# A change to a kernel

A Trainium2 kernel in raw Bass. Each change is traced through the code before it is run; then its result is given, and at the end why.

## The inputs

The reference program's inputs, by name, type and shape:

~~~text
x: float32 [6250, 128]
src: int32 [106250]
dst: int32 [106250]
edge_type_4: int32 [106250]
edge_weight: float32 [106250]
L0_gnn_W: float32 [128, 128]
L0_gnn_b: float32 [128]
L1_gnn_W1: float32 [4, 256, 128]
L1_gnn_b1: float32 [4, 128]
L1_gnn_W2: float32 [4, 128, 128]
L1_gnn_b2: float32 [4, 128]
L1_gnn_W_ih: float32 [384, 128]
L1_gnn_W_hh: float32 [384, 128]
L1_gnn_b_ih: float32 [384]
L1_gnn_b_hh: float32 [384]
~~~

## The kernel

This version passes the check below. Parts that the changes do not touch are left out, as marked.

~~~python
from contextlib import ExitStack
import math
import numpy as np
import concourse.bass as bass
from concourse import mybir
from concourse.alu_op_type import AluOpType as ALU
F32 = mybir.dt.float32
BF16 = mybir.dt.bfloat16
I32 = mybir.dt.int32
U8 = mybir.dt.uint8
ACT = mybir.ActivationFunctionType
AX = mybir.AxisListType.X
P = 128
WIN = 32
GT = 4
# ... lines 16 to 19 left out
CW = 125
# ... lines 21 to 24 left out
def gnn_program(nc, x, src, dst, etype, eweight, W0, b0, W1, b1, W2, b2, Wih, Whh, bih, bhh, out):
    N, D = x.shape
    E = src.shape[0]
    T = W1.shape[0]
    KEYS = WIN * T
    NCH = N // CW
# ... lines 31 to 37 left out
    NPAD = NW * WIN
# ... lines 39 to 42 left out
    TO = NBLK * PR
    OCT = TO * P
    HROWS, SG, DROP = 18, 2, 25
    OW = OCT // SG
    SEG = OW + DROP
# ... lines 48 to 53 left out
    EC = HROWS * TO
    NTF = (NR - 1) * TO + (SG - 1) * OW // P + -(-TAIL // P)
# ... lines 56 to 63 left out
    def first_past(c, tiles, count):
        return next((k for k in range(count) if progress(k * tiles) >= (c + 1) * CW), count)
# ... lines 66 to 69 left out
    h_tab = nc.dram_tensor("h_tab", [NCH * P, CW], F32).ap()
    c_tab = nc.dram_tensor("c_tab", [NCH * T, CW], F32).ap()
    key_tab = nc.dram_tensor("key_tab", [FT * P], BF16).ap()
    base_tab = nc.dram_tensor("base_tab", [NR * (NBLK + 1)], I32).ap()
    a_tab = nc.dram_tensor("a_tab", [NCH * P, CW], F32).ap()
    p_rows = p_tab.rearrange("n (t d) -> (n t) d", t=T)
    q_rows = q_tab.rearrange("n (t d) -> (n t) d", t=T)
    with ExitStack() as ctx:
# ... lines 78 to 81 left out
        FW = D + 2 * T + 2
        xs = sb("xs", [P, NCH + 1, FW])
        accs = sb("accs", [P, NPAD * T])
# ... lines 85 to 114 left out
        a_in = sb("a_in", [P, 2, CW])
# ... lines 116 to 121 left out
        ident = sb("ident", [P, P])
# ... lines 123 to 127 left out
        w2 = sb("w2", [P, T, D])
        b2s = sb("b2s", [T, D])
        wih = sb("wih", [P, 3, D])
        whh = sb("whh", [P, 3, D])
        b1r = sb("b1r", [P, T * D])
        bg = sb("bg", [P, 6])
        brz = sb("brz", [P, 2])
# ... lines 135 to 151 left out
        st = sb("st", [P, 3, T * D])
        h1b = sb("h1b", [P, 3, CW])
# ... lines 154 to 175 left out
        cntb = sb("cntb", [T + 1, 2, CW])
        g_cnt = cntb[:, 0, :]
        NGRP = -(-NTF // GT)
        R0, R1 = 6, 12
        HR = 4
        NPAIR = NCH // 2
# ... lines 182 to 249 left out
        pb = [ctx.enter_context(nc.psum_tensor(f"bank{i}", [P, 512], F32)) for i in range(8)]
# ... lines 251 to 266 left out
        s_g0 = [[sem(f"s_gather0_{q}_{h}") for h in range(2)] for q in range(R0)]
# ... lines 268 to 272 left out
        s_ld = [sem(f"s_ld{q}") for q in range(3)]
        s_q = [sem(f"s_qwin{q}") for q in range(NG)]
        class Steps:
            def __init__(self, key, names, ahead=1):
                self.sem, self.names, self.m, self.ahead = s[key], names.split(), len(names.split()), ahead
# ... lines 278 to 306 left out
        def load_first(eng, ap, to, ev):
            eng.dma_start(to[0:HROWS, :, :], segments(ap, 0, HROWS)).then_inc(s[ev], 16)
        def load_most(eng, ap, to, ev):
            eng.dma_start(to[HROWS:LR, :, :], segments(ap, HROWS, LR)).then_inc(s[ev], 16)
        def load_last(eng, ap, to, pads, ev):
            eng.wait_ge(s["pads"], pads)
            eng.dma_start(to[LR:NR - 1, :, :], segments(ap, LR, NR - 1)).then_inc(s[ev], 16)
            eng.dma_start(to[NR - 1:NR, 0, :], ap[E - LASTE:E - LASTE + SEG1].rearrange("(a e) -> a e", a=1)).then_inc(s[ev], 16)
            eng.dma_start(to[NR - 1:NR, SG - 1, 0:TAIL], ap[E - TAIL:E].rearrange("(a e) -> a e", a=1)).then_inc(s[ev], 16)
# ... lines 316 to 365 left out
        def sp_weights(eng):
            for to, ap in ((w1a, W1[:, 0:D, :].rearrange("t f g -> f t g")), (w1b, W1[:, D:2 * D, :].rearrange("t f g -> f t g")),
                           (w2, W2.rearrange("t f g -> f t g"))):
                eng.dma_start(to[:, :, :], ap).then_inc(s["w12_in"], 16)
            eng.dma_start(b2s[:, :], b2).then_inc(s["w12_in"], 16)
# ... lines 371 to 376 left out
        def sp_x(eng):
# ... lines 378 to 384 left out
            for a, b in PIECES:
                for h in HALVES:
                    eng.dma_start(xs[h, a:b, 0:D], x_mod[h, a:b, :]).then_inc(s["x_again"], 16)
        def act_prologue(eng):
# ... lines 389 to 392 left out
            def ld(to, ap):
                eng.dma_start(to, ap).then_inc(s["wload"], 16)
# ... lines 395 to 402 left out
        def act_weights(eng):
# ... lines 404 to 406 left out
            eng.activation(bg[:, :], pb[3][:, 384:390], ACT.Copy).then_inc(s["sets"], 1)
# ... lines 408 to 422 left out
        def act_early(eng, n):
            to = (src_t[:, 0:EC], word_t[:, 0:EC], w2_t[:, 0:EC, 0])[n]
            eng.wait_ge(s["preT"], n + 1)
            eng.activation(early_columns(to), pb[EARLY_BANK[n]][:, 0:EC].rearrange("e (k p) -> e k p", k=TO), ACT.Copy).then_inc(s["preC"], 1)
# ... lines 427 to 438 left out
        def act_root(eng, b, here):
            cols = slice(*here)
            eng.wait_ge(s["stats0"], 3 * b + 1)
            eng.activation(sd0[:, cols], var0[:, cols], ACT.Sqrt).then_inc(s["sqrt0"], 1)
        def act_edges(eng, arrays):
            for n in arrays:
                to = (src_t, typ_g, rel_g, w_g, src4_t, key_t)[n]
# ... lines 446 to 454 left out
        def act_wrap(eng, to, copied):
            eng.wait_ge(s["g_preC"], copied)
            eng.activation(to[:, NT:], to[:, 0:UT], ACT.Copy).then_inc(s["wrap"], 1)
        def pe_prologue(eng):
# ... lines 459 to 464 left out
            eng.transpose(pb[2][:, 0:D], w_raw[:, 0, :], ident[:, :]).then_inc(s["w0_in"], 1)
# ... lines 466 to 491 left out
        def pe_weights(eng):
# ... lines 493 to 497 left out
            eng.transpose(pb[3][:, 384:390], bg_raw, ident[0:6, 0:6]).then_inc(s["wT"], 1)
# ... lines 499 to 543 left out
        def pool_sums(eng):
            eng.memset(xs[:, :, :], 0.0).then_inc(s["xs_pad"], 1)
        in_order = [0]
        def seq(eng, ins):
            in_order[0] += 1
            ins.then_inc(s["step"], 1)
            eng.wait_ge(s["step"], in_order[0])
# ... lines 551 to 609 left out
        def dve_octets(eng):
# ... lines 611 to 613 left out
            eng.tensor_scalar(oct_d[0:NR, 0:NR], ident[0:NR, 0:NR], oct_n[:, 3:4], None, ALU.mult).then_inc(s["oct"], 1)
# ... lines 615 to 649 left out
        def dve_move(eng, k):
            d = 1 << k
            to, by = slice(0, SEG - d), slice(d, SEG)
            old, new = pack_r[k % 2], pack_r[1 - k % 2]
# ... lines 654 to 660 left out
        def dve_moved(eng):
            cols = slice(0, OW)
# ... lines 663 to 728 left out
        def dve_variance(eng, here):
            cols = slice(*here)
# ... lines 731 to 738 left out
        def dve_scales(eng, b, here):
            cols = slice(*here)
# ... lines 741 to 809 left out
        def layer(eng, step, chunk, sweep_start=None, sweep_end=None):
# ... lines 811 to 836 left out
        def pairs_in(eng, key, g, back=0, p=0):
            eng.wait_ge(s[key], g.pair + (RING * GP - back * GP + p))
        def bases(eng, pair, many, top=LASTB):
            _, v = nc.values_load_multi_w_load_instructions(
# ... lines 841 to 843 left out
        def first_rownos(eng, layer_no, table, ev):
            eng.tensor_copy(rowno[:, layer_no, :], table[:, 0:UT]).then_inc(s[ev], NG)
        def next_rownos(eng, layer_no, table, ev, g):
            eng.tensor_copy(rowno[:, layer_no, g.slot * GT:(g.slot + 1) * GT],
                            table[:, bass.ds(g.col + UT, GT)]).then_inc(s[ev], 1)
        def sums_in(eng, key, pairs):
            eng.wait_ge(s[key], pairs + RING * GP)
        def l0_pool(eng):
# ... lines 852 to 859 left out
            eng.memset(accs[:, 0:A0], 0.0).then_inc(s["zero"], 1)
# ... lines 861 to 869 left out
        def l0_dve(eng):
# ... lines 871 to 877 left out
            def hots(g):
                cols = bass.ds(g.col, GT)
# ... lines 880 to 909 left out
            def chunk(c, pairs, k):
                xc = xs[0:CW, bass.ds(c, 1), 0:D].rearrange("p a d -> p (a d)")
                if k == 0:
                    MP.wait(eng, "agg", c)
# ... lines 914 to 919 left out
                if k == 3:
                    MP.wait(eng, "q", c)
                    eng.wait_ge(s["st_q"], c * 16 + 16)
                    MD.done(eng.tensor_tensor(st[0:CW, 2, :], pb[5][0:CW, :], b1r[0:CW, :], ALU.add))
            layer(eng, step, chunk, sweep_start, sweep_end)
        def l0_act(eng):
            h0_stored(eng)
            eng.wait_ge(s["g_preT"], 6)
            eng.activation(accs[:, A0:], nought[:, :].to_broadcast([P, NPAD * T - A0]), ACT.Copy).then_inc(s["zeroed"], 1)
            MA.start(eng)
            def chunk(c, pairs, k):
                cols = bass.ds(c * CW, CW)
                if k == 0:
                    sums_in(eng, "acc0", pairs)
                    eng.wait_ge(s["st_c"], c * 16 + 16)
                    MP.wait(eng, "agg", c, 1)
                    MA.done(eng.activation(st[:, 0, 0:CW], acc0[:, cols], ACT.Copy))
                    MA.done(eng.activation(g_cnt[:, :], cnt[:, cols], ACT.Copy))
                if k == 1:
                    MD.wait(eng, "x1", c)
                    MA.done(eng.activation(xs[0:CW, bass.ds(c, 1), 0:D].rearrange("p a d -> p (a d)"), x1s, ACT.Copy))
# ... lines 941 to 945 left out
                if k == 2:
                    MP.wait(eng, "p", c)
                    eng.wait_ge(s["st_p"], c * 16 + 16)
                    MA.done(eng.activation(st[0:CW, 1, :], pb[7][0:CW, :], ACT.Copy))
                if k == 3:
                    eng.activation(acc0[:, cols], nought[:, :].to_broadcast([P, CW]), ACT.Copy)
                    MA.done(eng.activation(cnt[:, cols], nought[0:T + 1, :].to_broadcast([T + 1, CW]), ACT.Copy))
            layer(eng, lambda *a: None, chunk)
        def l0_pe(eng):
# ... lines 955 to 976 left out
            def chunk(c, pairs, k):
                if k == 0:
                    MA.wait(eng, "cnt", c)
                    MD.wait(eng, "x1", c, 1)
                    MP.done(eng.transpose(pb[6][0:CW, 0:D], st[:, 0, 0:CW], ident[:, :]))
                if k == 2:
                    MD.wait(eng, "h", c)
                    MA.wait(eng, "hT", c, 1)
                    MP.done(eng.transpose(pb[6][:, 256:256 + CW], st[0:CW, 0, P:2 * P], ident[0:CW, 0:CW]))
# ... lines 986 to 994 left out
        def l0_sp(eng):
            def store(kind, to, ap):
                eng.dma_start(to, ap).then_inc(s["st_" + kind], 16)
            def chunk(c, pairs, k):
                if k == 0:
                    MA.wait(eng, "cnt", c)
                    store("c", c_tab[bass.ds(c * T, T), :], g_cnt[0:T, :])
                if k == 1:
                    MA.wait(eng, "hT", c)
                    store("h", h_tab[bass.ds(c * P, P), :], h1s[:, :])
                if k == 2:
                    MA.wait(eng, "p", c)
                    store("p", p_tab[bass.ds(c * CW, CW), :], st[0:CW, 1, :])
                if k == 3:
                    MD.wait(eng, "q", c)
                    store("q", q_tab[bass.ds(c * CW, CW), :], st[0:CW, 2, :])
            layer(eng, lambda *a: None, chunk)
        ALL_STORED = 16 + 16 * NCH
        def l1_pool(eng):
# ... lines 1014 to 1023 left out
            def step(j, n, q, w, left):
                g = Group(j, n, q)
                eng.wait_ge(s["idx1"], g.gi + 1)
                eng.wait_ge(*grp("sum1", g, NG))
# ... lines 1028 to 1033 left out
        def l1_sp(eng):
            for k in ("st_p", "st_q", "st_h", "st_c"):
                eng.wait_ge(s[k], ALL_STORED)
            def chunk(c, pairs, k):
                if k == 0:
                    UD.wait(eng, "diff", c, 1)
                    eng.dma_start(h1s[:, :], h_tab[bass.ds(c * P, P), :]).then_inc(s["upd_ld"], 16)
                    eng.dma_start(g_cnt[0:T, :], c_tab[bass.ds(c * T, T), :]).then_inc(s["upd_ld"], 16)
                if k == NG - 1:
                    UD.wait(eng, "out", c)
                    eng.dma_start(out[bass.ds(c * CW, CW), :], o_st[0:CW, :]).then_inc(s["upd_st"], 16)
# ... lines 1045 to 1057 left out
            eng.wait_ge(s["upd_st"], 16 * NCH + 16)
        def l1_dve(eng):
            eng.sem_inc(s["hot1"], RING)
            eng.sem_inc(s["sum1"], RING)
# ... lines 1062 to 1067 left out
            MA.wait(eng, "zero", NCH - 1)
            def hots(g):
                eng.wait_ge(*grp("out1", g, NG))
                eng.tensor_tensor(hot[:, g.slot], mid(iota[:, :], GT), bcast(key_t[:, bass.ds(g.col, GT)], KEYS),
                                  ALU.is_equal).then_inc(s["hot1"], 1)
            def total(g):
# ... lines 1074 to 1076 left out
                eng.tensor_tensor(rows[:, g.two], pb[2 + g.two][:, :].rearrange("p (t d) -> p t d", d=D), G[:, g.slot],
                                  ALU.add).then_inc(s["sum1"], 1)
                next_rownos(eng, 1, src4_t, "idx1", g)
            def step(j, n, q, w, left):
# ... lines 1081 to 1086 left out
                for p in range(GP):
                    pairs_in(eng, "acc1", g, p=p)
                    a = accs[:, bass.ds(w * WIN * T, KEYS)]
# ... lines 1090 to 1094 left out
            def sweep_end(w):
                eng.wait_ge(s["hot1"], (w + 1) * (NB * NG) + RING)
# ... lines 1097 to 1099 left out
            def chunk(c, pairs, k):
                d, n_, z, r, h = gru[:, 4, :], gru[:, 3, :], gru[:, 2, :], gru[:, 1, :], h1s[:, :]
                if k == 1:
                    UA.wait(eng, "r", c)
                    UD.done(eng.scalar_tensor_tensor(d, pb[7][:, 128:128 + CW], bg[:, 5:6], r, ALU.add, ALU.mult))
                    UD.wait(eng, "rh", c)
                    UD.done(eng.tensor_tensor(d, pb[7][:, 0:CW], d, ALU.add))
                if k == 2:
                    UA.wait(eng, "n", c)
                    UD.done(eng.tensor_tensor(d, h, n_, ALU.subtract))
# ... lines 1110 to 1114 left out
                    eng.wait_ge(s["upd_st"], c * 16 + 16)
                    UD.done(eng.tensor_tensor(o_st[0:CW, :], pb[7][0:CW, 256:256 + D],
                                              xs[0:CW, bass.ds(c, 1), 0:D].rearrange("p a d -> p (a d)"), ALU.add))
            layer(eng, step, chunk, sweep_start, sweep_end)
        def l1_act(eng):
# ... lines 1120 to 1122 left out
            eng.activation(tiny[:, 1:2], tiny[:, 0:1], ACT.Sigmoid)
# ... lines 1124 to 1127 left out
            def relu(g):
                eng.wait_ge(*grp("sum1", g))
# ... lines 1130 to 1140 left out
            def chunk(c, pairs, k):
                if k == 0:
                    UP.wait(eng, "agg", c)
                    UP.wait(eng, "gates", c, 1)
                    UA.done(eng.activation(gru[:, 0, :], pb[6][:, 0:CW], ACT.Copy))
                if k == 1:
                    UP.wait(eng, "gates", c)
                    UD.wait(eng, "zdiff", c, 1)
                    UA.done(eng.activation(gru[:, 1, :], pb[6][:, 128:128 + CW], ACT.Sigmoid, bias=brz[:, 0:1]))
                    UA.done(eng.activation(gru[:, 2, :], pb[6][:, 256:256 + CW], ACT.Sigmoid, bias=brz[:, 1:2]))
                if k == 2:
                    UD.wait(eng, "pre", c)
                    UD.wait(eng, "new", c, 1)
                    UA.done(eng.activation(gru[:, 3, :], gru[:, 4, :], ACT.Tanh, bias=bg[:, 2:3]))
            layer(eng, step, chunk, sweep_start)
        def l1_pe(eng):
# ... lines 1157 to 1161 left out
            MD.wait(eng, "q", NCH - 1)
            MA.wait(eng, "p", NCH - 1)
            def turn(g):
                eng.wait_ge(*grp("hot1", g))
                eng.wait_ge(*grp("tc1", g, 2))
                for t in range(GT):
                    ins = eng.transpose(pb[g.two][:, t * P:(t + 1) * P], hot[:, g.slot, t, :], ident[:, :])
                ins.then_inc(s["tr1"], 1)
            def expand(g):
                eng.wait_ge(*grp("tc1", g))
                eng.wait_ge(s_q[g.slot], g.loaded)
                eng.wait_ge(*grp("sum1", g, 2))
# ... lines 1174 to 1196 left out
            def chunk(c, pairs, k):
                agg, h = gru[:, 0, :], h1s[:, :]
                if k == 0:
                    sums_in(eng, "acc1", pairs)
                    eng.wait_ge(s["upd_ld"], c * 32 + 32)
                    UA.wait(eng, "agg", c, 1)
                    keys = accs[:, bass.ds(c * (CW * T), CW * T)].rearrange("p (n t) -> p t n", t=T)
                    for t in range(T):
                        eng.matmul(pb[6][:, 0:CW], w2[:, t, :], keys[:, t, :], start=(t == 0), stop=False)
                    UP.done(eng.matmul(pb[6][:, 0:CW], b2s[:, :], g_cnt[0:T, :], start=False, stop=True))
                if k == 1:
                    UA.wait(eng, "agg", c)
                    UA.wait(eng, "z", c, 1)
                    UD.wait(eng, "pre", c, 1)
                    for g in range(2):
                        o = pb[6][:, 128 * (g + 1):128 * (g + 1) + CW]
                        eng.matmul(o, wih[:, g, :], agg, start=True, stop=False)
                        eng.matmul(o, whh[:, g, :], h, start=False, stop=True)
                    eng.matmul(pb[7][:, 0:CW], wih[:, 2, :], agg, start=True, stop=True)
                    UP.done(eng.matmul(pb[7][:, 128:128 + CW], whh[:, 2, :], h, start=True, stop=True))
                if k == 2:
                    UD.wait(eng, "new", c)
# ... lines 1219 to 1242 stand in the diff
        LASTU = NUNIT - 1
        NSPREAD = LASTU - 2
        def summed(u):
            return first_past(UNITS[u][-1], TO, NOCT)
        def starts(u):
            return max(summed(u), math.ceil(8 + 3.75 * u))
        STAGES = "tr sT w0 x1 hT h1 p pe q qe lt lc lw la".split()
        WIDE = (0, 1, 2, 3, 4, 5, 6, 7, 7, 8, 8, 9, 9, 10)
# ... lines 1251 to 1253 left out
        SPREAD = [{n: starts(u) + d for n, d in zip(STAGES, NEARER.get(NSPREAD - 1 - u, WIDE))} for u in range(NSPREAD)]
        assert all(b["p"] >= a["lc"] for a, b in zip(SPREAD, SPREAD[1:]))
        STEP_OF = {LASTU - 2: tuple(summed(LASTU - 2) + i for i in range(4)), LASTU - 1: (NOCT - 2, NOCT - 1),
                   LASTU: tuple(NOCT + i for i in range(3))}
        assert summed(LASTU - 1) <= NOCT - 2 and summed(LASTU) == NOCT and STEP_OF[LASTU - 2][3] < NOCT
        def spread(stage, o):
            return [u for u in range(NSPREAD) if SPREAD[u][stage] == o]
# ... lines 1261 to 1268 left out
        def h_cols(u):
            return slice(0, len(UNITS[u]) * CW)
        def octet_rows(eng, o, table):
            for t in range(TO):
# ... lines 1273 to 1275 left out
                eng.indirect_dma_start(slot0(o % R0)[:, t, 0:D], None, table,
# ... lines 1277 to 1290 left out
        def f0_dve(eng):
            var2, sq2, r2 = mv2[0:CW, :, 1], sd2[0:CW, :], rs2[0:CW, :]
            def hots(o):
                cols, G0 = slice(o * TO, (o + 1) * TO), slot0(o % R0)
                if o >= HR:
                    eng.wait_ge(s["out0"], o - HR + 1)
                eng.tensor_copy(G0[:, :, D + 2 * T:FW], w2_t[:, cols, :])
                eng.tensor_tensor(G0[:, :, D:D + 2 * T].rearrange("p t (h k) -> p t h k", h=2),
                                  iota_p[:, 0:T].unsqueeze(1).unsqueeze(1).to_broadcast([P, TO, 2, T]),
                                  typ2[:, cols, :].unsqueeze(3).to_broadcast([P, TO, 2, T]), ALU.is_equal)
                eng.tensor_tensor(ones_of(o % HR), mid(iota_p[:, 0:CW], TO), bcast(rel_t[:, cols], CW),
                                  ALU.is_equal).then_inc(s["hot0"], 1)
            def pair_stats(q):
# ... lines 1304 to 1317 left out
                seq(eng, eng.tensor_tensor(r, mean_e, mean_o, ALU.subtract))
# ... lines 1319 to 1338 left out
            def loop_rows(p):
# ... lines 1340 to 1342 left out
                for k, c in enumerate(UNITS[p]):
                    eng.scalar_tensor_tensor(xs[0:CW, c, 0:D], h_in[p % 2][:, k, :], xs[0:CW, c, FW - 1:FW], xs[0:CW, c, 0:D],
                                             ALU.mult, ALU.add)
                eng.tensor_tensor(xs[0:CW, c0:c1, D:D + T], xs[0:CW, c0:c1, D:D + T], xs[0:CW, c0:c1, D + T:D + 2 * T], ALU.add)
                eng.tensor_tensor(xs[0:CW, c0:c1, FW - 2:FW - 1], xs[0:CW, c0:c1, FW - 2:FW - 1], xs[0:CW, c0:c1, FW - 1:FW],
                                  ALU.add).then_inc(s["c_lp"], 1)
            def loop_messages(p):
                for k, c in enumerate(UNITS[p]):
# ... lines 1351 to 1356 left out
                    for t in range(T):
                        ins = eng.tensor_scalar(m_rows[:, k, t * D:(t + 1) * D], m_rows[:, k, t * D:(t + 1) * D], 0.0,
                                                xs[0:CW, c, D + T + t:D + T + t + 1], ALU.max, ALU.mult)
                    ins.then_inc(s["c_lm"], 1)
            def bias_rows(p):
                eng.wait_ge(s["c_lp"], p + 1)
                eng.wait_ge(s_xl[p % 2], 16 * (p // 2 + 1))
                for k, c in enumerate(UNITS[p]):
                    row = x_in[p % 2][:, k, :]
                    ins = eng.scalar_tensor_tensor(row, b0bc[0:CW, :], xs[0:CW, c, FW - 2:FW - 1], row, ALU.mult, ALU.add)
                seq(eng, ins)
            def x1_rows(p):
                eng.wait_ge(s["c_w0"], p + 1)
                cs, n = UNITS[p], len(UNITS[p])
                eng.tensor_tensor(xs[0:CW, cs[0]:cs[0] + n, 0:D], turn_bank[0:CW, 0:n * D].rearrange("p (c d) -> p c d", c=n),
                                  x_in[p % 2][:, 0:n, :], ALU.add).then_inc(s["c_x1"], 1)
            def variance(p):
# ... lines 1374 to 1376 left out
                for k, c in enumerate(UNITS[p]):
                    ins = eng.bn_stats(stats2[0:CW, k, :], xs[0:CW, c, 0:D])
# ... lines 1379 to 1383 left out
            def normalize(p):
# ... lines 1385 to 1392 left out
                for k, c in enumerate(UNITS[p]):
                    ins = eng.tensor_scalar(st[0:CW, 0, k * D:(k + 1) * D], xs[0:CW, c, 0:D], mv2[0:CW, k, 0:1],
                                            rs2[0:CW, k:k + 1], ALU.subtract, ALU.mult)
# ... lines 1396 to 1402 left out
            def gather_sums(o, b):
# ... lines 1404 to 1407 left out
                for n, m in ((0, from_t), (1, next_t)):
                    a = xs[0:CW, bass.ds(b + n, 1), :].rearrange("p a f -> p (a f)")
# ... lines 1410 to 1430 left out
            for o in range(1, STEPS0):
                if o + SEEN0 < NOCT:
                    hots(o + SEEN0)
                if 1 <= o <= NOCT:
                    if o == 1:
                        eng.wait_ge(s["basein"], 16)
                    if (o - 1) % 4 == 0:
                        first = bases(eng, NR * NBLK + o - 1, 4, NCH - 1)
# ... lines 1439 to 1444 left out
                if o in MOVES_AT:
                    dve_move(eng, MOVES_AT.index(o))
# ... lines 1447 to 1473 left out
        def f0_act(eng):
# ... lines 1475 to 1480 left out
            def weigh_early(o):
# ... lines 1482 to 1484 left out
                for t in range(TO):
                    c = k * TO + t
                    ins = eng.activation(G0[:, t, 0:D], G0[:, t, 0:D], ACT.Relu, bias=sh[:, c:c + 1], scale=sc[:, c:c + 1])
# ... lines 1488 to 1499 left out
            def table_rows_normal(i):
                batch = next(k for k, (a, b) in enumerate(T_BATCHES) if a <= T_PIECES[i][0] < b)
                eng.wait_ge(s["stats0"], 3 * batch + 3)
                for c in range(*T_PIECES[i]):
                    row = t_rows[i][:, c - T_PIECES[i][0], :]
                    ins = eng.activation(row, row, ACT.Relu, bias=shift0[:, c:c + 1], scale=sd0[:, c:c + 1])
# ... lines 1506 to 1524 left out
            def p_out(p):
# ... lines 1526 to 1530 left out
                for c in UNITS[p]:
                    if 2 <= c < NCH - 1:
# ... lines 1533 to 1605 left out
            zero(accs[:, 0:F0])
            zero(accs[:, F0:Z0])
# ... lines 1608 to 1611 left out
        def f0_pe(eng):
# ... lines 1613 to 1627 left out
            def sums_turned(p):
# ... lines 1629 to 1631 left out
                for k, c in enumerate(UNITS[p]):
                    eng.transpose(turn_bank[:, k * CW:(k + 1) * CW], xs[0:CW, c, 0:D], ident[0:CW, 0:CW])
                for k, c in enumerate(UNITS[p]):
                    ins = eng.transpose(counts_bank[:, k * CW:(k + 1) * CW], xs[0:CW, c, D:D + T], ident[0:CW, 0:CW])
# ... lines 1636 to 1642 left out
            def turned(p):
# ... lines 1644 to 1649 left out
                for k in range(len(UNITS[p])):
                    ins = eng.transpose(pb[4][:, k * CW:(k + 1) * CW], st[0:CW, 0, k * D:(k + 1) * D], ident[0:CW, 0:CW])
                ins.then_inc(s["c_hT"], 1)
            def rows_of(p, weights, before, done):
# ... lines 1654 to 1656 left out
                if before is not None:
# ... lines 1658 to 1672 left out
            def loops_turned(p):
                eng.wait_ge(s["c_qe"], products[0])
                for k, c in enumerate(UNITS[p]):
# ... lines 1676 to 1678 left out
                    for t in range(T):
                        ins = eng.transpose(pb[PQ_BANK[c % 2]][:, t * CW:(t + 1) * CW], m_rows[:, k, t * D:(t + 1) * D], ident[0:CW, 0:CW])
                    ins.then_inc(s["c_lt"], 1)
            def loops_summed(p):
# ... lines 1683 to 1688 left out
                to = loop_out[:, 0:n * CW].rearrange("p (k n) -> p k n", k=n)
                for t in range(T):
                    ins = eng.matmul(to, w2[:, t, :], mT[:, 0:n, t * CW:(t + 1) * CW], start=t == 0, stop=t == T - 1)
# ... lines 1692 to 1733 left out
        def f0_sp(eng):
            c_rows = c_tab.rearrange("(c t) n -> t c n", t=T)
            h_rows = h_tab.rearrange("(c f) n -> f c n", f=P)
            a_rows = a_tab.rearrange("(c f) n -> f c n", f=P)
            h0_mod = h0_tab.rearrange("(c p) d -> p c d", p=CW)
            def x_rows_of(p):
                cs, n = UNITS[p], len(UNITS[p])
                eng.dma_start(x_in[p % 2][:, 0:n, :], x_mod[:, cs[0]:cs[0] + n, :]).then_inc(s_xl[p % 2], 16)
            def h0_rows_of(p):
                cs, n = UNITS[p], len(UNITS[p])
                eng.dma_start(h_in[p % 2][:, 0:n, :], h0_mod[:, cs[0]:cs[0] + n, :]).then_inc(s_hl[p % 2], 16)
# ... lines 1745 to 1758 left out
            def p_rows_out(p):
                cs, n = UNITS[p], len(UNITS[p])
                for c in cs:
# ... lines 1762 to 1764 left out
                eng.dma_start(h_rows[:, cs[0]:cs[0] + n, :], h1b[:, 0:n, :]).then_inc(s["st_h"], 16)
            def q_rows_out(p):
                eng.wait_ge(s["c_qe"], p + 1)
                cs, n = UNITS[p], len(UNITS[p])
                for c in cs:
                    for h in HALVES:
                        eng.dma_start(q_tab[c * CW:(c + 1) * CW, :][h], q_st(c)[h]).then_inc(s["st_q"], 16)
            def counts_out(p):
                eng.wait_ge(s["c_cnt"], p + 1)
                cs, n = UNITS[p], len(UNITS[p])
                eng.dma_start(c_rows[:, cs[0]:cs[0] + n, :], cntb[0:T, 0:n, :]).then_inc(s["st_c"], 16)
            def loops_stored(p):
                eng.wait_ge(s["c_la"], p + 1)
                cs, n = UNITS[p], len(UNITS[p])
                eng.dma_start(a_rows[:, cs[0]:cs[0] + n, :],
# ... lines 1780 to 1805 left out
        PQ_STORED = 16 + 32 * NCH
        def f1_pool(eng):
# ... lines 1808 to 1810 left out
            for g in range(NGRP):
                if g == 2 * NG:
                    eng.wait_ge(s["c_lw"], NUNIT)
                if g == 2 * NG + 2:
                    eng.wait_ge(s["c_lt"], NCH)
# ... lines 1816 to 1823 left out
        def f1_sp(eng):
# ... lines 1825 to 1832 left out
                    b = base[g % NG * GP + p]
                    eng.dma_start(qwin[:, g % NG, p, :], q_rows[bass.ds(b * T, KEYS), :]).then_inc(s_q[g % NG], 16)
            def keys_of(o):
                if o >= 2:
                    eng.wait_ge(s["hot1"], 2 * o - 2)
                row = key_tab[o * TO * P:(o + 1) * TO * P].rearrange("(a e) -> a e", a=1)
                eng.dma_start(key_rows[o % 2], row.to_broadcast([P, TO * P])).then_inc(s_k[o % 2], 16)
            eng.wait_ge(s["key_st"], 16)
# ... lines 1841 to 1854 stand in the diff
                        base = bases(eng, (g + 2) * GP, NG * GP)
# ... lines 1856 to 1866 stand in the diff
                eng.wait_ge(s[k], PQ_STORED)
            def hots(g):
                if g >= NG:
                    eng.wait_ge(s["out1"], g - NG + 1)
                eng.tensor_tensor(hot[:, g % NG], mid(iota_p, GT), bcast(key_t[:, g * GT:(g + 1) * GT], KEYS), ALU.is_equal)
                o, half = divmod(g, 2)
                eng.wait_ge(s_k[o % 2], 16 * (o // 2 + 1))
                if g >= HT:
                    eng.wait_ge(s["exp1"], g - HT + 1)
                eng.tensor_scalar(hotT[:, g % HT, :], key_rows[o % 2][:, half * GT * P:(half + 1) * GT * P], part[:, :], None,
                                  ALU.is_equal).then_inc(s["hot1"], 1)
            def total(g):
                eng.wait_ge(s["exp1"], g + 1)
                eng.wait_ge(s_g1[g % R1], gathered1(g))
                got = pb[2 + g % 2][:, :].rearrange("p (t d) -> p t d", d=D)
# ... lines 1882 to 1906 stand in the diff
                    eng.wait_ge(s["c_pe"], NCH)
                if g % NG == 0:
                    base[:] = bases(eng, g * GP, NG * GP)
                eng.wait_ge(s["out1"], g + 1)
                for p in range(GP):
                    if g or p:
                        eng.wait_ge(s["acc1"], g * GP + p)
                    a = accs[:, bass.ds(base[g % NG * GP + p] * T, KEYS)]
                    eng.tensor_tensor(a, pb[4 + g % 2][:, p * KEYS:(p + 1) * KEYS], a, ALU.add).then_inc(s["acc1"], 1)
            base = []
            for g in range(-3, STEPS1):
                if 0 <= g - 1 < NGRP:
                    add_up(g - 1)
                if 0 <= g + 1 < NGRP:
# ... lines 1921 to 1933 stand in the diff
            def relu(g):
                eng.wait_ge(s["sum1"], g + 1)
# ... lines 1936 to 1955 stand in the diff
            for k, n in (("c_h1", NUNIT), ("c_pe", NCH), ("c_qe", NUNIT), ("c_lc", NCH), ("c_la", NUNIT)):
                eng.wait_ge(s[k], n)
            def expand(g):
                eng.wait_ge(s["hot1"], g + 1)
                eng.wait_ge(s_q[g % NG], 16 * GP * (g // NG + 1))
                for t in range(min(GT, NTF - g * GT)):
                    ins = eng.matmul(pb[2 + g % 2][:, t * D:(t + 1) * D], hotT[:, g % HT, t * P:(t + 1) * P],
                                     qwin[:, g % NG, t // PR, :], start=True, stop=True)
                ins.then_inc(s["exp1"], 1)
            def sums(g):
                eng.wait_ge(s["relu1"], g + 1)
                last = min(GT, NTF - g * GT) - 1
                for t in range(last + 1):
                    p = t // PR
                    ins = eng.matmul(pb[4 + g % 2][:, p * KEYS:(p + 1) * KEYS], slot1(g % R1)[:, t, :], hot[:, g % NG, t, :],
# ... lines 1971 to 2012 stand in the diff
            ordered = nc.values_load(flag_i[0:1, 0:1], engines=[eng.engine], min_val=0, max_val=1)
            before = in_order[0]
            with eng.If(ordered):
                for f in fast:
                    f(eng)
            in_order[0] = before
            with eng.Else():
# ... lines 2020 to 2023 left out
        def _(eng):
# ... lines 2025 to 2048 left out
        def pe_any_edges(eng):
            pe_edges(eng, slice(0, 4))
            pe_weights(eng)
            pe_edges(eng, slice(4, 6))
        @block.scalar
        def _(eng):
# ... lines 2055 to 2060 left out
        def _(eng):
# ... lines 2062 to 2066 left out
        def _(eng):
# ... lines 2068 to 2073 left out
        def _(eng):
# ... lines 2075 to 2093 left out
~~~

## The check

Each version is built for the chip and then run in the instruction-level simulator with its race detector on. The run must end, and the outputs must be finite and agree with the reference within bounds. A version can fail by a data race, a semaphore race, a deadlock, NaN or inf, wrong values, a read of memory that it has not written, or a refusal by the build. The simulator fills memory that was never written with NaN and refuses most reads of bytes that still belong to an earlier tile. The race detector takes semaphore waits and drains, with what follows from them, as order. Queue order serves between TensorE's matmuls and transposes, except in the row-tile case below; on another engine it does not order a compute instruction's write after an earlier compute instruction's read, whatever the distance. It also counts as data races, when nothing orders them, two engines on one PSUM bank and 32-partition quadrant, reads included; two matmuls from different row tiles of one tiling mode into one bank and quadrant; and two Pool instructions in which different Q7 cores both read or both write the same 16 partitions, the cores being counted from each operand's start partition. A wait on an engine's compute instruction covers its earlier compute instructions. Most reads of SBUF or PSUM bytes last written under another tensor's name are refused, padding included.

## Change 1, to the kernel above

~~~diff
--- before.py
+++ after.py
@@ -1219,24 +1219,44 @@
                     UD.wait(eng, "out", c, 1)
                     UP.done(eng.transpose(pb[7][0:CW, 256:256 + D], gru[:, 4, :], ident[:, :]))
             layer(eng, step, chunk, sweep_start)
-        READY1 = [first_past(2 * u + 1, GT, NGRP) for u in range(NPAIR)]
-        assert all(b - a >= 6 for a, b in zip(READY1, READY1[1:]))
+        UPDATES = [range(2 * u, 2 * u + 2) for u in range(NPAIR - 1)] + [range(NCH - 2, NCH - 1), range(NCH - 1, NCH)]
+        NUPD = len(UPDATES)
+        U48, U49 = NUPD - 2, NUPD - 1
+        READY1 = [first_past(cs[-1], GT, NGRP) for cs in UPDATES]
+        U_STAGES = "ld rec agg aggc gate rz pre tanh new out add st".split()
+        U_USUAL, U_SOON, U_LAST = (-1, 1, 1, 2, 3, 3, 4, 4, 5, 6, 7, 8), (-1, 1, 1, 1, 2, 2, 3, 3, 4, 5, 6, 7), (-1, 0, 1, 2, 3, 3, 4, 4, 5, 6, 7, 8)
+        U_STEP = [{n: READY1[u] + d for n, d in zip(U_STAGES, {U48: U_SOON, U49: U_LAST}.get(u, U_USUAL)) if n != "ld" or u < U48}
+                  for u in range(NUPD)]
+        assert all(b - a >= 6 for a, b in zip(READY1, READY1[1:U48])) and READY1[U49] == NGRP
+        assert READY1[U48] - READY1[U48 - 1] >= 2 and READY1[U49] - READY1[U48] >= 3
         def ready(u):
             return READY1[u]
-        def unit_at(g, after):
-            return READY1.index(g - after) if g - after in READY1 else None
+        def unit_at(g, stage):
+            return next((u for u in range(NUPD) if U_STEP[u].get(stage) == g), None)
+        def free_of(u):
+            return min(u, U48)
+        def cols(u):
+            return {U48: slice(0, CW), U49: slice(CW, 2 * CW)}.get(u, slice(0, 2 * CW))
         N2 = 2 * CW
         agg_n, r_n, z_n, n_n, d_n = (stf[:, 2 * i * CW:2 * (i + 1) * CW] for i in range(5))
         o_n = stf[0:CW, 10 * CW:10 * CW + 2 * D].rearrange("p (c d) -> p c d", c=2)
         h1_all = h1b[:, 0:2, :].rearrange("p a n -> p (a n)")
         a_all = a_in[:, :, :].rearrange("p a n -> p (a n)")
         cnt_all = cntb[0:T, :, :].rearrange("p a n -> p (a n)")
+        h1_end, a_end, cnt_end = accs[:, 0:N2], accs[:, N2:2 * N2], accs[0:T, 2 * N2:3 * N2]
+        def gate_ps(u):
+            if u == U49:
+                return pb[2][:, 0:CW], pb[2][:, CW:N2], pb[3][:, 0:CW], pb[3][:, CW:N2]
+            return tuple(a[:, cols(u)] for a in (of_r, of_h, of_z, of_n))
+        def old_h(u):
+            return (h1_end if u >= U48 else h1_all)[:, cols(u)]
+        def agg_ps(u):
+            return (pb[1][:, P:P + N2] if u >= U48 else pb[6][:, 0:N2])[:, cols(u)]
         turned_out = pb[6][0:CW, 2 * P:2 * P + 2 * D].rearrange("p (c d) -> p c d", c=2)
         of_r, of_h, of_z, of_n = pb[7][:, 0:N2], pb[7][:, N2:2 * N2], pb[0][:, 0:N2], pb[0][:, N2:2 * N2]
         assert 10 * CW + 2 * D <= 3 * T * D
         STEPS0 = NOCT + 5
         STEPS1 = NGRP + 12
-        U_AGG, U_AGGC, U_GATE, U_RZ, U_PRE, U_TANH, U_NEW, U_OUT, U_ADD, U_ST = 1, 2, 3, 3, 4, 4, 5, 6, 7, 8
         SEEN0, WEIGHED0 = 3, 1
         UNITS = [range(0, 1)] + [range(2 * p - 1, 2 * p + 1) for p in range(1, NPAIR)] + [range(NCH - 1, NCH)]
         NUNIT = len(UNITS)
@@ -1841,14 +1861,21 @@
             eng.wait_ge(s["acc0"], NOCT)
             keys_of(0)
             keys_of(1)
+            def pair_rows(u, h, c, a):
+                for to, table, k in ((h, h_tab, P), (c, c_tab, T), (a, a_tab, P)):
+                    eng.dma_start(to, table.rearrange("(c f) n -> f c n", f=k)[:, 2 * u:2 * u + 2, :]).then_inc(s_ld[u % 3], 16)
             def node_rows(u):
                 if u:
                     eng.wait_ge(s["u_new"], u)
-                for to, table, k in ((h1b[:, 0:2, :], h_tab, P), (cntb[0:T, :, :], c_tab, T), (a_in[:, :, :], a_tab, P)):
-                    eng.dma_start(to, table.rearrange("(c f) n -> f c n", f=k)[:, 2 * u:2 * u + 2, :]).then_inc(s_ld[u % 3], 16)
+                pair_rows(u, h1b[:, 0:2, :], cntb[0:T, :, :], a_in[:, :, :])
+                if u == U48 - 1:
+                    eng.wait_ge(s["u_agg"], 1)
+                    pair_rows(U48, *(t.rearrange("p (a n) -> p a n", a=2) for t in (h1_end, cnt_end, a_end)))
             def finished(u):
+                cs, k = UPDATES[u], 1 if u == U49 else 0
                 eng.wait_ge(s["u_add"], u + 1)
-                eng.dma_start(out.rearrange("(c p) d -> p c d", p=CW)[:, 2 * u:2 * u + 2, :], o_n).then_inc(s["upd_st"], 16)
+                eng.dma_start(out.rearrange("(c p) d -> p c d", p=CW)[:, cs[0]:cs[-1] + 1, :],
+                              o_n[:, k:k + len(cs), :]).then_inc(s["upd_st"], 16)
             for g in range(-2, STEPS1):
                 if g + 2 < NGRP:
                     if (g + 2) % NG == 0:
@@ -1856,11 +1883,11 @@
                     windows(g + 2, base)
                 if g >= 0 and g % 2 == 1 and (g + 1) // 2 + 1 < NOCT:
                     keys_of((g + 1) // 2 + 1)
-                if (u := unit_at(g, -1)) is not None:
+                if (u := unit_at(g, "ld")) is not None:
                     node_rows(u)
-                if (u := unit_at(g, U_ST)) is not None:
+                if (u := unit_at(g, "st")) is not None:
                     finished(u)
-            eng.wait_ge(s["upd_st"], 16 * NPAIR + 16)
+            eng.wait_ge(s["upd_st"], 16 * NUPD + 16)
         def f1_dve(eng):
             dve_gate_bias(eng)
             for k in ("st_p", "st_q"):
@@ -1882,25 +1909,31 @@
                 n = min(GT, NTF - g * GT)
                 eng.tensor_tensor(slot1(g % R1)[:, 0:n], got[:, 0:n], slot1(g % R1)[:, 0:n], ALU.add).then_inc(s["sum1"], 1)
             def with_loops(u):
+                c = cols(u)
                 eng.wait_ge(s["u_agg"], u + 1)
                 if u:
-                    eng.wait_ge(s["u_gate"], u)
-                eng.tensor_tensor(agg_n, pb[6][:, 0:N2], a_all, ALU.add).then_inc(s["u_aggc"], 1)
+                    eng.wait_ge(s["u_gate"], free_of(u))
+                eng.tensor_tensor(agg_n[:, c], agg_ps(u), (a_end if u >= U48 else a_all)[:, c], ALU.add).then_inc(s["u_aggc"], 1)
             def candidate(u):
+                c = cols(u)
                 eng.wait_ge(s["u_rz"], u + 1)
                 if u:
-                    eng.wait_ge(s["u_out"], u)
-                seq(eng, eng.scalar_tensor_tensor(d_n, of_h, bg[:, 5:6], r_n, ALU.add, ALU.mult))
-                eng.tensor_tensor(d_n, of_n, d_n, ALU.add).then_inc(s["u_pre"], 1)
+                    eng.wait_ge(s["u_out"], free_of(u))
+                _, of_h, _, of_n = gate_ps(u)
+                seq(eng, eng.scalar_tensor_tensor(d_n[:, c], of_h, bg[:, 5:6], r_n[:, c], ALU.add, ALU.mult))
+                eng.tensor_tensor(d_n[:, c], of_n, d_n[:, c], ALU.add).then_inc(s["u_pre"], 1)
             def blend(u):
+                c = cols(u)
                 eng.wait_ge(s["u_tanh"], u + 1)
-                seq(eng, eng.tensor_tensor(d_n, h1_all, n_n, ALU.subtract))
-                seq(eng, eng.tensor_tensor(d_n, d_n, z_n, ALU.mult))
-                eng.tensor_tensor(d_n, d_n, n_n, ALU.add).then_inc(s["u_new"], 1)
+                seq(eng, eng.tensor_tensor(d_n[:, c], old_h(u), n_n[:, c], ALU.subtract))
+                seq(eng, eng.tensor_tensor(d_n[:, c], d_n[:, c], z_n[:, c], ALU.mult))
+                eng.tensor_tensor(d_n[:, c], d_n[:, c], n_n[:, c], ALU.add).then_inc(s["u_new"], 1)
             def add_x(u):
+                cs, k = UPDATES[u], 1 if u == U49 else 0
                 eng.wait_ge(s["u_out"], u + 1)
-                eng.wait_ge(s["upd_st"], u * 16 + 16)
-                eng.tensor_tensor(o_n, turned_out, xs[0:CW, 2 * u:2 * u + 2, 0:D], ALU.add).then_inc(s["u_add"], 1)
+                eng.wait_ge(s["upd_st"], free_of(u) * 16 + 16)
+                eng.tensor_tensor(o_n[:, k:k + len(cs), :], turned_out[:, k:k + len(cs), :], xs[0:CW, cs[0]:cs[-1] + 1, 0:D],
+                                  ALU.add).then_inc(s["u_add"], 1)
             def add_up(g):
                 if g == 0:
                     eng.wait_ge(s["zeroed"], 2)
@@ -1921,13 +1954,13 @@
                     total(g + 1)
                 if g + 3 < NGRP:
                     hots(g + 3)
-                if (u := unit_at(g, U_ADD)) is not None:
+                if (u := unit_at(g, "add")) is not None:
                     add_x(u)
-                if (u := unit_at(g, U_PRE)) is not None:
+                if (u := unit_at(g, "pre")) is not None:
                     candidate(u)
-                if (u := unit_at(g, U_NEW)) is not None:
+                if (u := unit_at(g, "new")) is not None:
                     blend(u)
-                if (u := unit_at(g, U_AGGC)) is not None:
+                if (u := unit_at(g, "aggc")) is not None:
                     with_loops(u)
         def f1_act(eng):
             eng.activation(tiny[:, 1:2], tiny[:, 0:1], ACT.Sigmoid)
@@ -1936,20 +1969,23 @@
                 eng.activation(slot1(g % R1), slot1(g % R1), ACT.Relu).then_inc(s["relu1"], 1)
             def gates(u):
                 eng.wait_ge(s["u_gate"], u + 1)
+                c = cols(u)
                 if u:
-                    eng.wait_ge(s["u_new"], u)
-                eng.activation(r_n, of_r, ACT.Sigmoid, bias=brz[:, 0:1])
-                eng.activation(z_n, of_z, ACT.Sigmoid, bias=brz[:, 1:2]).then_inc(s["u_rz"], 1)
+                    eng.wait_ge(s["u_new"], free_of(u))
+                of_r, _, of_z, _ = gate_ps(u)
+                eng.activation(r_n[:, c], of_r, ACT.Sigmoid, bias=brz[:, 0:1])
+                eng.activation(z_n[:, c], of_z, ACT.Sigmoid, bias=brz[:, 1:2]).then_inc(s["u_rz"], 1)
             def tanh(u):
                 eng.wait_ge(s["u_pre"], u + 1)
-                eng.activation(n_n, d_n, ACT.Tanh, bias=bg[:, 2:3]).then_inc(s["u_tanh"], 1)
+                c = cols(u)
+                eng.activation(n_n[:, c], d_n[:, c], ACT.Tanh, bias=bg[:, 2:3]).then_inc(s["u_tanh"], 1)
             eng.wait_ge(s["c_q"], NUNIT)
             for g in range(-1, STEPS1):
                 if g + 1 < NGRP:
                     relu(g + 1)
-                if (u := unit_at(g, U_TANH)) is not None:
+                if (u := unit_at(g, "tanh")) is not None:
                     tanh(u)
-                if (u := unit_at(g, U_RZ)) is not None:
+                if (u := unit_at(g, "rz")) is not None:
                     gates(u)
         def f1_pe(eng):
             eng.wait_ge(s["acc0"], NOCT)
@@ -1971,42 +2007,58 @@
                                      start=t % PR == 0, stop=t % PR == PR - 1 or t == last)
                 ins.then_inc(s["out1"], 1)
             def recurrent(u):
-                eng.wait_ge(s_ld[u % 3], 48 * (u // 3 + 1))
+                if u < U49:
+                    eng.wait_ge(s_ld[u % 3], 48 * (u // 3 + 1))
+                else:
+                    eng.wait_ge(s["sum1"], NGRP)
                 if u:
-                    eng.wait_ge(s["u_rz"], u)
-                    eng.wait_ge(s["u_pre"], u)
-                eng.matmul(of_h, whh[:, 2, :], h1_all, start=True, stop=True)
+                    eng.wait_ge(s["u_rz"], free_of(u))
+                    eng.wait_ge(s["u_pre"], free_of(u))
+                of_r, of_h, of_z, _ = gate_ps(u)
+                eng.matmul(of_h, whh[:, 2, :], old_h(u), start=True, stop=True)
                 for k, to in enumerate((of_r, of_z)):
-                    eng.matmul(to, whh[:, k, :], h1_all, start=True, stop=False)
+                    eng.matmul(to, whh[:, k, :], old_h(u), start=True, stop=False)
             def agg_of(u):
+                cs = UPDATES[u]
                 eng.wait_ge(s["acc1"], ready(u) * GP)
-                if u:
-                    eng.wait_ge(s["u_add"], u)
-                keys = accs[:, u * N2 * T:(u + 1) * N2 * T].rearrange("p (n t) -> p t n", t=T)
+                if u < U48:
+                    if u:
+                        eng.wait_ge(s["u_add"], u)
+                else:
+                    eng.wait_ge(s["hot1"], NGRP)
+                    eng.wait_ge(s["u_aggc"], u)
+                keys = accs[:, cs[0] * CW * T:(cs[-1] + 1) * CW * T].rearrange("p (n t) -> p t n", t=T)
                 for t in range(T):
-                    eng.matmul(pb[6][:, 0:N2], w2[:, t, :], keys[:, t, :], start=(t == 0), stop=False)
-                eng.matmul(pb[6][:, 0:N2], b2s[:, :], cnt_all, start=False, stop=True).then_inc(s["u_agg"], 1)
+                    eng.matmul(agg_ps(u), w2[:, t, :], keys[:, t, :], start=(t == 0), stop=False)
+                eng.matmul(agg_ps(u), b2s[:, :], (cnt_end if u >= U48 else cnt_all)[:, cols(u)], start=False,
+                           stop=True).then_inc(s["u_agg"], 1)
             def gates_of(u):
+                c = cols(u)
                 eng.wait_ge(s["u_aggc"], u + 1)
+                of_r, _, of_z, of_n = gate_ps(u)
                 for k, to in enumerate((of_r, of_z)):
-                    eng.matmul(to, wih[:, k, :], agg_n, start=False, stop=True)
-                eng.matmul(of_n, wih[:, 2, :], agg_n, start=True, stop=True).then_inc(s["u_gate"], 1)
+                    eng.matmul(to, wih[:, k, :], agg_n[:, c], start=False, stop=True)
+                eng.matmul(of_n, wih[:, 2, :], agg_n[:, c], start=True, stop=True).then_inc(s["u_gate"], 1)
             def turned(u):
                 eng.wait_ge(s["u_new"], u + 1)
-                for k in range(2):
-                    ins = eng.transpose(turned_out[:, k, :], d_n[:, k * CW:(k + 1) * CW], ident[:, :])
+                if u >= U48:
+                    eng.wait_ge(s["u_add"], u)
+                for k in range(len(UPDATES[u])):
+                    c = cols(u).start + k * CW
+                    ins = eng.transpose(turned_out[:, c // CW, :], d_n[:, c:c + CW], ident[:, :])
                 ins.then_inc(s["u_out"], 1)
             for g in range(-2, STEPS1):
                 if g + 2 < NGRP:
                     expand(g + 2)
                 if 0 <= g < NGRP:
                     sums(g)
-                if (u := unit_at(g, U_OUT)) is not None:
+                if (u := unit_at(g, "out")) is not None:
                     turned(u)
-                if (u := unit_at(g, U_AGG)) is not None:
+                if (u := unit_at(g, "rec")) is not None:
                     recurrent(u)
+                if (u := unit_at(g, "agg")) is not None:
                     agg_of(u)
-                if (u := unit_at(g, U_GATE)) is not None:
+                if (u := unit_at(g, "gate")) is not None:
                     gates_of(u)
         def choose(eng, fast, general):
             eng.wait_ge(s["prep"], 1)
~~~

### Trace

1. Hunks in order.
 - Host plan: `UPDATES` splits the last pair into two single-chunk updates U48 and U49. It adds `NUPD`, `U_STEP`, `free_of`, `cols`; views `h1_end`, `a_end`, `cnt_end` in `accs` columns 0 to 3*N2; `gate_ps` (pb[2]/pb[3] for U49); `agg_ps` (pb[1] from column P for both).
 - SP: `pair_rows` early for U48, stores per update, final `upd_st` count.
 - DVE: `with_loops`, `candidate`, `blend`, `add_x` take column halves, and all but `blend` take `free_of` waits.
 - ACT: `gates` and `tanh` take column halves, and `gates` a `free_of` wait.
 - PE: `recurrent`, `agg_of`, `gates_of`, `turned`; `rec` becomes a stage of its own.

2. Indices. The slices `range(2 * u, 2 * u + 2)` for u up to NPAIR-2 plus two singles cover chunks 0 to NCH-1 once each. NUPD = NPAIR+1, U48 = NPAIR-1, U49 = NPAIR. The names suggest NCH = 50, so U48 = 24 and U49 = 25; these numbers are used below as an example. `cols(24)` is 0:125 and `cols(25)` is 125:250. In `turned`, `c // CW` gives 0 and 1 for a pair, 0 for 24, 1 for 25; `add_x` and `finished` use k = 0 and 1. These agree.

3. New bytes in `accs`. `h1_end`, `a_end`, `cnt_end` take columns 0 to 749 under the name `accs`, so no name is crossed. Do the DMAs overwrite sums still wanted? Update 0 reads columns 0 to 999 in `agg_of(0)`, after `acc1 >= ready(0) * GP`. SP issues the new rows after `eng.wait_ge(s["u_agg"], 1)`, which follows that read and the additions before it. `first_past` makes later additions lie past node 249, as the first update already required. Updates 24 and 25 read keys from column 24000 on, far from 750. Closed as far as `progress`, left out, is the lower bound its use implies.

4. Load semaphore. Update 24 uses s_ld[0], 23 uses s_ld[2], 21 used s_ld[0] before. SP reaches `pair_rows(U48, ...)` after `u_new >= 23`, so update 22 has blended and 21's rows were waited for long before. `recurrent(24)` waits 48*9 = 432: updates 0, 3, ..., 24 are nine. The Trainium skill warns of two DMAs in flight filling one count; here the wait takes the full total of all issued, so it closes. `recurrent(25)` skips the load wait, but PE has already passed 432 in update 24 and the load brought both chunks. DVE reads `a_end` and `h1_end` behind `u_agg`, which PE raises after that wait.

5. PSUM bank 1. `agg_ps` writes columns 128 to 377. Bank sharing matters because the Trainium skill's PSUM page counts two engines on one bank and quadrant as a collision, reads included. The definition of `iota_p` is left out; if it lies in columns 0 to 127, the only visible late reader is `hots`, and `eng.wait_ge(s["hot1"], NGRP)` puts all of those before the matmuls. `first_mm` clears bits, not data. `agg_of(25)` also waits `u_aggc >= 25`, so DVE has finished reading update 24's half.

6. Banks 2 and 3 for update 25. `expand` writes them and `total` reads them. `recurrent(25)` waits `sum1 >= NGRP`, so every `total` has finished, and all expands precede it on PE. Flags: in pb[2] of_h is complete before of_r starts, then r accumulates; in pb[3] of_z starts, accumulates, then of_n starts. No open group has its bits cleared before its last matmul. In pb[7]/pb[0] update 24 has the same order. ACT reads r and z after `u_gate`, DVE reads h and n after `u_rz`: no overlap.

7. Bank 6. Updates up to 23 keep `u_add >= u` before their agg. `turned(24)` waits `u_add >= 24` and `turned(25)` waits `u_add >= 25`, so DVE's `add_x` read precedes each new transpose.

8. SBUF halves. `with_loops(25)` waits only `u_gate >= 24`: update 23 used the whole of `agg_n`, update 24 only the other half. `candidate(25)` waits `u_out >= 24`, `gates(25)` waits `u_new >= 24`; these release update 23's full-width d_n, r_n, z_n. `tanh(25)` waits `u_pre(25)`, whose DVE predecessors include blend(23). `add_x(25)` waits 24*16+16 on `upd_st`, with the store of 23 landed; store 24 reads `o_n[:, 0]`, 25 writes `o_n[:, 1]`. Increments of store 24 come after DVE already met that same value in `add_x(24)`, so no wait is met ambiguously. The final 16*26+16 counts every store.

9. Program order. Let a, b, c be READY1 of 23, 24, 25. Question: can `recurrent(24)` at PE step b+1 wait on something later on PE? It needs `u_rz >= 24` and `u_pre >= 24`, hence `gates_of(23)` at PE step a+3. In one step PE runs `rec` before `gate`. With b = a+2 both fall on step a+3 and PE would block on itself: a deadlock, and the assert `>= 2` admits it.

10. Is the gap 2? `progress` is left out. The removed assert, over all pairs of the passing code, had gaps of at least 6 groups for two chunks, which points to about 3 per chunk or more. `math.ceil(8 + 3.75 * u)` paces a pair at 3.75 octets; `keys_of` serves two groups per octet, giving about 7.5 groups per pair and 3.75 per chunk. The new assert of at least 3 from b to c, although c is clipped to NGRP, fits that. A gap of 3 or 4 is expected; the deadlock stays possible, not shown.

11. Walk with b = a+3, c = a+6.
 - PE a+4: sums, rec(24). It needs DVE a+4 `pre(23)`, which stands after add_up(a+3), total(a+5); those need PE steps up to a+3, already issued. Then agg(24); `hot1 >= NGRP` means hots(c-1) at DVE step c-4 = a+2. DVE's aggc(24) ends step a+4.
 - PE a+5 gates_of(24); ACT a+5 rz after blend(23) at DVE a+5.
 - PE a+6 turned(23), then rec(25); total(NGRP-1) ran at DVE a+4. DVE a+6 finishes the last `add_up`, then pre(24).
 - PE a+7 agg(25), DVE a+8 aggc(25), PE a+8 turned(24) after add(23) at DVE a+7.
 - DVE a+9 add(24), after SP a+8 stored 23. Step c+8 for the last store lies within NGRP+12.
 With c-b = 5, hots(c-1) falls at DVE step b+1 ahead of aggc(24), so the wait is still met. Stages of 23, 24, 25 never share a step, so `unit_at` skips none.

12. Operand legality: each DVE addition has at most one PSUM input; outputs stay within one bank; partitions start at 0; the DMA views match [128, 2, 125] and [4, 2, 125]. Nothing refused.

13. Forecast: no fault follows from the printed lines. The riskiest new access is the DMA into `accs` columns 0 to 749, closed by `eng.wait_ge(s["u_agg"], 1)`; the bank-1 sums are closed by the `hot1` wait. The remaining doubt is a readiness gap of 2 (deadlock), which the pacing makes unlikely. The version is expected to pass.

Verdict before the run: it passes the check (chance of passing: 80 in 100).

### Result

The version passed the check. It also gave the right result on a Trainium2 chip.

## Why change 1 passed

A near version failed with a data race:

~~~text
PsumBankConflict: PSUM bank conflict (core 0): PE WRITE(bank7) and the earlier Activation READ(bank7) both use PSUM bank 7, partitions 0-31, and nothing orders them: the earlier instruction is Activation instruction #1415 and engine PE is only synchronized with Activation instructions through #1414.
Prior Instruction I-7424 : ACT Activation wait:S[s_u_new]>=24 out=[dt.float32@st_set+250:[[1536, 128], [1, 125]]] in=[dt.float32@bank7_set:[[512, 128], [1, 125]], dt.float32@brz_set:[[2, 128], [1, 1]], 1, 0] func=ActivationFunctionType.Sigmoid 
[cut]
~~~

From that version to this one (the hunks that bear on the fault; 3 others are left out):

~~~diff
--- before.py
+++ after.py
@@ -1245,4 +1245,8 @@
         cnt_all = cntb[0:T, :, :].rearrange("p a n -> p (a n)")
         h1_end, a_end, cnt_end = accs[:, 0:N2], accs[:, N2:2 * N2], accs[0:T, 2 * N2:3 * N2]
+        def gate_ps(u):
+            if u == U49:
+                return pb[2][:, 0:CW], pb[2][:, CW:N2], pb[3][:, 0:CW], pb[3][:, CW:N2]
+            return tuple(a[:, cols(u)] for a in (of_r, of_h, of_z, of_n))
         def old_h(u):
             return (h1_end if u >= U48 else h1_all)[:, cols(u)]
@@ -1968,6 +1973,7 @@
                 if u:
                     eng.wait_ge(s["u_new"], free_of(u))
-                eng.activation(r_n[:, c], of_r[:, c], ACT.Sigmoid, bias=brz[:, 0:1])
-                eng.activation(z_n[:, c], of_z[:, c], ACT.Sigmoid, bias=brz[:, 1:2]).then_inc(s["u_rz"], 1)
+                of_r, _, of_z, _ = gate_ps(u)
+                eng.activation(r_n[:, c], of_r, ACT.Sigmoid, bias=brz[:, 0:1])
+                eng.activation(z_n[:, c], of_z, ACT.Sigmoid, bias=brz[:, 1:2]).then_inc(s["u_rz"], 1)
             def tanh(u):
                 eng.wait_ge(s["u_pre"], u + 1)
@@ -2004,16 +2010,22 @@
                 if u < U49:
                     eng.wait_ge(s_ld[u % 3], 48 * (u // 3 + 1))
+                else:
+                    eng.wait_ge(s["sum1"], NGRP)
                 if u:
                     eng.wait_ge(s["u_rz"], free_of(u))
                     eng.wait_ge(s["u_pre"], free_of(u))
-                c = cols(u)
-                eng.matmul(of_h[:, c], whh[:, 2, :], old_h(u), start=True, stop=True)
+                of_r, of_h, of_z, _ = gate_ps(u)
+                eng.matmul(of_h, whh[:, 2, :], old_h(u), start=True, stop=True)
                 for k, to in enumerate((of_r, of_z)):
-                    eng.matmul(to[:, c], whh[:, k, :], old_h(u), start=True, stop=False)
+                    eng.matmul(to, whh[:, k, :], old_h(u), start=True, stop=False)
             def agg_of(u):
                 cs = UPDATES[u]
                 eng.wait_ge(s["acc1"], ready(u) * GP)
-                if u and u < U48:
-                    eng.wait_ge(s["u_add"], u)
+                if u < U48:
+                    if u:
+                        eng.wait_ge(s["u_add"], u)
+                else:
+                    eng.wait_ge(s["hot1"], NGRP)
+                    eng.wait_ge(s["u_aggc"], u)
                 keys = accs[:, cs[0] * CW * T:(cs[-1] + 1) * CW * T].rearrange("p (n t) -> p t n", t=T)
                 for t in range(T):
~~~

The easiest place to break is the start of the last update's recurrent matmuls. Apart from `sum1`, which this version adds, `recurrent(25)` waits only for `u_rz` and `u_pre` at `free_of(25)`, which is 24. That covers updates 0 to 23 and says nothing of `gates(24)`.

In the near version both last updates kept their gates in the banks of `of_r, of_h, of_z, of_n`, in different column halves. The message names an ACT Sigmoid reading bank7, 125 columns from 0, writing `st_set+250`, with `S[s_u_new]>=24`. That is the r gate of update 24: update 25 would write at offset 375. The PE write is not named, but in `f1_pe` only `recurrent` and `gates_of` write bank 7, and the first of these after this read is `recurrent(25)`, whose weak waits leave the read unordered.

The deciding rule is in the message and agrees with the Trainium skill's PSUM page: two engines on one bank and quadrant conflict, reads included, even at disjoint columns.

The line that keeps it right is `return pb[2][:, 0:CW], pb[2][:, CW:N2], pb[3][:, 0:CW], pb[3][:, CW:N2]`. Update 25 then shares no gate bank with update 24. Banks 2 and 3 were the `expand` banks, and `eng.wait_ge(s["sum1"], NGRP)` holds PE until DVE has read every one.

The trace in hindsight. The forecast was right. Step 6 decided it: update 25's gates sit in banks 2 and 3, and `sum1 >= NGRP` frees them. It did not say that `free_of` leaves update 24's gate reads unordered, which is why separate banks are needed; step 13 named the `accs` DMA as riskiest instead.

The near message's wait on 24 bears out the assumed U48 = 24, so NCH = 50.

Step 5 rested on the left-out `iota_p`, step 3 on the left-out `progress`, and step 10 guessed the gap. The pass shows that the deadlock of step 9, at a gap of 2, does not occur with this schedule.

To carry over. When a change splits an update into column halves and relaxes its waits to an earlier count, check each PSUM bank both halves use: disjoint columns do not separate two engines in one bank and quadrant, so the second half needs its own bank or a full wait.
